# A change to a kernel

A Trainium2 kernel in raw Bass. Each change is traced through the code before it is run; then its result is given, and at the end why.

## The inputs

From the reference program:

~~~python
kernel_name = 'mk_recurrent_d1_jaxref_r4_28ca3b'
~~~

The reference program's inputs, by name, type and shape:

~~~text
L0_attn_input_tensor: float32 [2, 4096, 256]
L0_attn_Wx: float32 [512, 256]
L0_attn_Wz: float32 [512, 256]
L0_attn_conv_w: float32 [512, 1, 4]
L0_attn_conv_b: float32 [512]
L0_attn_Wb: float32 [512, 512]
L0_attn_Wc: float32 [512, 512]
L0_attn_Wdt: float32 [8, 512]
L0_attn_b_dt: float32 [8]
L0_attn_log_a: float32 [8]
L0_attn_d_param: float32 [8]
L0_attn_gn_w: float32 [512]
L0_attn_gn_b: float32 [512]
L0_attn_Wout: float32 [256, 512]
L0_ffn_Wr: float32 [256, 8]
L0_ffn_br: float32 [8]
L0_ffn_W_up: float32 [4, 256, 682]
L0_ffn_b_up: float32 [4, 682]
L0_ffn_W_down: float32 [8, 682, 256]
L0_ffn_b_down: float32 [8, 256]
~~~

## The kernel

This version passes the check below. Parts that the changes do not touch are left out, as marked.

~~~python
import math
from contextlib import ExitStack
import concourse.bass as bass
from concourse import mybir
F32 = mybir.dt.float32
F32R = mybir.dt.float32r
BF16 = mybir.dt.bfloat16
I32 = mybir.dt.int32
U32 = mybir.dt.uint32
ALU = mybir.AluOpType
ACT = mybir.ActivationFunctionType
AX = mybir.AxisListType
P = 128
BLK = 512
CH = BLK // P
# ... lines 16 to 20 left out
C_MID, C_HIGH, C_ONE = 1019, 1020, 1021
C_DOWN, C_DHIGH = 1022, 1023
# ... lines 23 to 25 left out
        self.B, self.L, self.D = x.shape
        self.INNER = wx.shape[1]
        self.KT = self.D // P
        self.MT = self.INNER // P
        self.H = rows.shape[2]
        self.HD = self.INNER // self.H
# ... lines 32 to 34 left out
        self.FT = self.F // P
        self.T = self.B * self.L
        self.NB = self.T // BLK
        self.NT = self.T // P
# ... lines 39 to 43 left out
        self.HC = self.HALF // P
# ... lines 45 to 53 left out
def phase_front(nc, s, t, x_blk, ins, block, sems):
    KT, MT, H, E, D = s.KT, s.MT, s.H, s.E, s.D
    NB, NT, GT, SEG = s.NB, s.NT, s.GT, s.SEG
# ... lines 57 to 59 left out
    EARLY = 2
# ... lines 61 to 63 left out
    with ExitStack() as ctx:
        def sem(name):
            return sems.enter_context(nc.semaphore(name))
        def sb(name, shape, dt=F32):
            return ctx.enter_context(nc.sbuf_tensor(name, shape, dt))
# ... lines 69 to 98 left out
        cst_loaded, wx_loaded, small_loaded = (sem(f"a_{n}_loaded") for n in ("cst", "wx", "small"))
        x_loaded = [sem(f"a_x_loaded{i}") for i in range(NX)]
        wx_hi_done, wx_lo_done = sem("a_wx_hi"), sem("a_wx_lo")
        stat_done, var_done, dev_done, inv_done, norm_step = (
            sem(f"a_{n}") for n in ("stat", "var", "dev", "inv", "norm_step"))
        xn_ready, xnT_ready, xn_hi_ready, xn_lo_ready = (
# ... lines 105 to 126 left out
        def _(dve):
            v = nc.vector
            done = [0]
            def stats(b, c):
# ... lines 131 to 135 left out
                n.then_inc(stat_done, 1)
                dve.wait_ge(stat_done, b + 1)
# ... lines 138 to 169 left out
            def lo_part(b, k):
                dve.wait_ge(xn_hi_ready, KT * b + k + 1)
                v.tensor_tensor(xn_lo[b % 2][:, k, :], ps_t[k][:, :], xn_hi[b % 2][:, k, :].bitcast(F32),
                                ALU.subtract).then_inc(xn_lo_ready, 1)
# ... lines 174 to 204 left out
            v.tensor_tensor(wx_lo[:, :, :], wx[:, :, :], wx_hi[:, :, :].bitcast(F32), ALU.subtract).then_inc(
# ... lines 206 to 235 left out
            def do(ins_, name=None):
                done[0] += 1
                ins_.then_inc(vec, 1)
                dve.wait_ge(vec, done[0])
                if name:
                    steps[name] = done[0]
# ... lines 242 to 281 left out
        def _(act):
            act.wait_ge(norm_step, 1)
            nc.scalar.activation(warm[:, 1:2], warm[:, 0:1], ACT.Sqrt)
            for dst, src in smalls:
                act.dma_start(dst, src).then_inc(small_loaded, 16)
# ... lines 287 to 291 left out
            def hi_part(b, k):
                act.wait_ge(xnT_ready, KT * b + k + 1)
# ... lines 294 to 386 left out
        def _(pool):
            def polish(g):
                lo, hi = GROUPS[g]
                n, cols, first = CH * (hi - lo), slice(CH * lo, CH * hi), 7 * (g - EARLY) + 4 * EARLY + 1
# ... lines 391 to 396 left out
                pool.wait_ge(norm_step, first + 3)
                gp.tensor_tensor(half[:, 0:n], sq[:, 0:n], var[:, 0:n], ALU.mult).then_inc(norm_step, 1)
                pool.wait_ge(norm_step, first + 4)
                gp.tensor_scalar(sq[:, 0:n], half[:, 0:n], -0.5, 1.5, ALU.mult, ALU.add).then_inc(norm_step, 1)
                pool.wait_ge(norm_step, first + 5)
                gp.tensor_tensor(rstd[:, cols], sq[:, 0:n], inv[:, cols], ALU.mult).then_inc(norm_step, 1)
                pool.wait_ge(norm_step, first + 6)
                gp.tensor_tensor(nmr[:, cols], neg[:, 0:n], rstd[:, cols], ALU.mult).then_inc(norm_step, 1)
                pool.wait_ge(norm_step, first + 7)
            def layer_norm(b):
# ... lines 407 to 410 left out
                if b >= 2:
                    pool.wait_ge(xnT_ready, KT * (b - 1))
# ... lines 413 to 424 left out
            for b in range(-1, NB - 1):
# ... lines 426 to 433 left out
                if b in W_AT:
# ... lines 435 to 437 left out
                    nc.gpsimd.tensor_tensor(t.wbc_lo[n][:, k, :], w_raw[i % 2],
                                            t.wbc_hi[n][:, k, :].bitcast(F32), ALU.subtract).then_inc(w_lo, 1)
                if b in X0_AT:
                    m = X0_AT.index(b)
                    pool.wait_ge(x0_hi, m + 1)
                    nc.gpsimd.tensor_tensor(t.x_lo[0][:, m, :], x0_raw[:, m, :], t.x_hi[0][:, m, :].bitcast(F32),
                                            ALU.subtract).then_inc(x0_lo, 1)
            for m in range(MT):
                pool.wait_ge(x1_hi, m + 1)
                nc.gpsimd.tensor_tensor(t.x_lo[1][:, m, :], x2[1][:, m, :], t.x_hi[1][:, m, :].bitcast(F32),
                                        ALU.subtract).then_inc(x1_lo, 1)
        @block.tensor
        def _(pe):
            def turn(b):
                pe.wait_ge(xn_ready, b + 1)
                for k in range(KT):
# ... lines 454 to 457 left out
                    mm.then_inc(xnT_ready, 1)
# ... lines 459 to 534 left out
            pe.matmul(ps_t[0][:, 0:NT * H], t.tri, flat, start=True, stop=True).then_inc(ten, 1)
            pe.matmul(ps_t[1][:, 0:NT * H], t.ones, flat, start=True, stop=True).then_inc(ten, 1)
# ... lines 537 to 552 left out
        def _(sp):
            def load_x(b):
                if b >= NX:
                    sp.wait_ge(xn_ready, b - NX + 1)
                sp.dma_start(xin[b % NX], x_blk[b]).then_inc(x_loaded[b % NX], 16)
# ... lines 558 to 568 left out
            sp.dma_start(t.cst[:, :], ins["const"]).then_inc(cst_loaded, 16)
# ... lines 570 to 595 left out
def scan_buffers(nc, s, t, ctx):
# ... lines 597 to 605 left out
    t.own = {n: ctx.enter_context(nc.sbuf_tensor(n, shape, F32)) for n, shape in own}
    t.own.update({n: ctx.enter_context(nc.sbuf_tensor(n, shape, I32)) for n, shape in whole_numbers})
    t.own["zero_b"] = ctx.enter_context(nc.sbuf_tensor("zero_b", [P, BLK], BF16))
def phase_scan(nc, s, t, block, sems, x):
    MT, H, HD, NB, NT = s.MT, s.H, s.HD, s.NB, s.NT
    E, LW, GT, SEG = s.E, s.LW, s.GT, s.SEG
# ... lines 612 to 615 left out
    SPAN = s.BPB * CH
    NX, NR = 3, 3
    assert NT == NB * CH == 64 and s.CAP == LO * LO and E % EG == 0 and 2 * ROUNDS == BITS and ROUNDS < SLOTS
    def sem(name):
        return sems.enter_context(nc.semaphore(name))
# ... lines 621 to 628 left out
    mix, x_dt, b_w, c_dec, state = (own[n] for n in ("mix", "x_dt", "b_w", "c_dec", "state"))
    ps_g, ps_y, ps_s, ps_xb, ps_r, ps_pb, ps_pc = (t.ps[0:2], t.ps[2], t.ps[3], t.ps[4], t.ps[5], t.ps[6],
                                                   t.ps[7])
    zero, chosen, tries, thr, delta, cand, part, kept, met, lim, lim2, counts, zero_b, lists, idx_f = (
        own[n] for n in ("zero", "chosen", "tries", "thr", "delta", "cand", "part", "kept", "met", "lim", "lim2",
                         "counts", "zero_b", "lists", "idx_f"))
# ... lines 635 to 650 left out
    dx_ready, stat_done = sem("b_dx"), sem("b_stat")
# ... lines 652 to 655 left out
    row_ready, exp_ready, mix_ready, y_mm, s_mm, y_ready, state_scaled, state_ready = (
        sem(f"b_{n}") for n in ("row", "exp", "mix", "ymm", "smm", "y", "sscaled", "state"))
    t.c_ready, t.g_ready, t.c_dec_ready, t.y_ready, t.x_turned, t.dx_ready, t.stat_done = (
        c_ready, g_ready, c_dec_ready, y_ready, x_turned, dx_ready, stat_done)
    t.lists_read, t.zero_stored, t.y_stored = lists_read, zero_stored, y_stored
    LAST = (NB - 1) * CH
# ... lines 662 to 666 left out
    def updates(g):
        return g - g // SPAN
# ... lines 669 to 671 left out
    def _(dve):
# ... lines 673 to 676 left out
        def do(ins, name=None):
            n[0] += 1
            ins.then_inc(sel_step, 1)
            dve.wait_ge(sel_step, n[0])
            if name:
                steps[name] = n[0]
# ... lines 683 to 689 left out
        def next_bits(i):
# ... lines 691 to 695 left out
            v.tensor_scalar(delta[:, :], met[:, :], t.cst[:, low:low + 1], None, ALU.mult).then_inc(bit_step, 1)
# ... lines 697 to 736 left out
        def list_slots(k):
            until(dve, tile_used, k - 1)
            for digit, ones, done in ((lo, one_lo, one_lo_done), (hi, one_hi, one_hi_done)):
                v.tensor_tensor(ones[k % 2][:, :, :].rearrange("p (a e) l -> p a e l", e=E),
                                digit[:, 2 * k:2 * k + 2, :].unsqueeze(3).to_broadcast([P, 2, E, LO]),
                                t.iota[:, 0:LO].unsqueeze(1).unsqueeze(1).to_broadcast([P, 2, E, LO]),
                                ALU.is_equal).then_inc(done, 1)
        def read_lists():
# ... lines 745 to 748 left out
                                      ALU.mult, ALU.add))
            for e4 in range(EG):
                for r in range(EG):
# ... lines 752 to 761 stand in the diff
            v.tensor_tensor(x_dt[:, :].rearrange("p (h n) -> p h n", h=H), x_heads, heads(t.dt, g),
                            ALU.mult).then_inc(x_dt_ready, 1)
            dve.wait_ge(exp_ready, g + 1)
            dve.wait_ge(g_ready, g + 1)
            for i in range(2):
# ... lines 767 to 772 stand in the diff
                dve.wait_ge(b_turned, updates(g) + 1)
                v.tensor_tensor(b_w[:, :].rearrange("p (h n) -> p h n", h=H), x_heads, heads(t.wst, g),
                                ALU.mult).then_inc(b_w_ready, 1)
            if g < ROUNDS:
                next_bits(g)
            if b:
                if c == 0:
                    dve.wait_ge(y_ready, g)
                v.bn_stats(t.ystat[:, b - 1, c, :], yb[(b - 1) % 2][:, c, :]).then_inc(stat_done, 1)
            if SLOTS <= g < SLOTS + CH:
# ... lines 783 to 805 stand in the diff
        high, low = (t.cst[:, C_BIT + i:C_BIT + BITS:2] for i in range(2))
        do(v.tensor_copy(tries[:, :, 0], low))
        do(v.tensor_copy(tries[:, :, 1], high))
        do(v.tensor_tensor(tries[:, :, 2], low, high, ALU.add))
# ... lines 810 to 817 stand in the diff
            until(sp, exp_ready, g - NR + 1)
            sp.dma_start(cum_row[g % NR][:, :, :], t.cum_dram[g].partition_broadcast(P)).then_inc(
                cum_loaded[g % NR], 16)
        def load_ecum(g):
            until(sp, c_dec_ready, g - 1)
            for a in range(2):
                sp.dma_start(ecum_row[g % 2][a * HD:(a + 1) * HD, :, :],
                             t.ecum_dram[g].rearrange("(m a) c -> a m c", a=2)[a].partition_broadcast(HD)
# ... lines 826 to 847 left out
        for g in range(NT):
# ... lines 849 to 851 left out
            if c == 1 and b:
                sp.wait_ge(y_ready, CH * b)
# ... lines 854 to 857 left out
            if c == 2:
                sp.dma_start(t.ffn_blk[b], zero[:, :, :].to_broadcast([P, CH, s.D])).then_inc(zero_stored, 16)
# ... lines 860 to 867 left out
        sp.wait_ge(y_ready, NT)
        sp.dma_start(t.y_dram[NB - 1], yb[(NB - 1) % 2][:, :, :]).then_inc(y_stored[(NB - 1) % 2], 16)
    t.y_last = yb[(NB - 1) % 2]
    @block.gpsimd
    def _(pool):
# ... lines 873 to 877 left out
        def lo_part(b, m):
            pool.wait_ge(x_hi_ready, parts(b, m))
            nc.gpsimd.tensor_tensor(x_lo[b % 2][:, m, :], x2[b % NX][:, m, :], x_hi[b % 2][:, m, :].bitcast(F32),
                                    ALU.subtract).then_inc(x_lo_ready, 1)
# ... lines 882 to 891 left out
        def scale_x(b, m):
# ... lines 893 to 898 left out
            if b >= 2:
                pool.wait_ge(stat_done, MT * (b - 2) + m + 1)
# ... lines 901 to 904 left out
        def list_values(k):
# ... lines 906 to 911 left out
            nc.gpsimd.tensor_scalar(val_lo[k % 2][:, :, 1, :], one_lo[k % 2][:, :, :],
                                    t.cst[:, C_PIDX:C_PIDX + 1], 0.0, ALU.mult, ALU.add).then_inc(val_done, 1)
# ... lines 914 to 970 left out
    def _(pe):
# ... lines 972 to 1036 left out
        for g in range(NT):
            b, c = g // CH, g % CH
            cols = slice(c * P, (c + 1) * P)
            first, last = g % SPAN == 0, g % SPAN == SPAN - 1
# ... lines 1041 to 1083 left out
            if not last:
                until(pe, state_ready, updates(g))
                pe.wait_ge(b_w_ready, updates(g) + 1)
# ... lines 1087 to 1091 left out
                mm.then_inc(s_mm, 1)
            if not first:
                pe.wait_ge(state_ready, updates(g))
# ... lines 1095 to 1103 left out
def expert_parts(nc, s, t, ctx, sems, ins):
    MT, KT, FT, F, HC, NH, E, GS, HALF = s.MT, s.KT, s.FT, s.F, s.HC, s.NH, s.E, s.GS, s.HALF
    NG = 3
    x = Tiles()
    def sem(name):
        return sems.enter_context(nc.semaphore(name))
    def sb(name, shape, dt=F32):
        return ctx.enter_context(nc.sbuf_tensor(name, shape, dt))
# ... lines 1112 to 1115 left out
    up_hi, up_lo, mid, mid_hi, mid_lo = [], [], [], [], []
# ... lines 1117 to 1127 left out
    low, share = sb("mid_lo0", [P, 3, HALF], F32R), sb("share", [P, HALF])
# ... lines 1129 to 1132 left out
    t.moments = sb("moments", [P, 2, s.B, MT])
# ... lines 1134 to 1138 left out
    xg.append(sb("xg2", [P, HC, s.ROW]))
# ... lines 1140 to 1142 left out
    dn_raw.append(sb("dn_raw1", [P, FT, s.D]))
    dn_hi.append(sb("dn_hi1", [P, FT, s.D], F32R))
    dn_lo = [sb(f"dn_lo{i}", [P, FT - 1, s.D], F32R) for i in range(2)]
    ob = [sb(f"ob{i}", [P, HC, s.D]) for i in range(2)]
    for part, k, name in ((mid_hi, FT, "mid_hi1"), (mid_lo, FT - 1, "mid_lo1")):
        a = sb(name, [P, k, HALF], F32R)
        part.append([a[:, f, :] for f in range(k)])
    t.wo_lo = sb("wo_lo", [P, MT, s.D], F32R)
# ... lines 1151 to 1156 stand in the diff
    x.passes = passes = [(u, u // NH, u % NH) for u in range(E * NH)]
    up_loaded, dn_loaded = ([sem(f"f_{n}_loaded{i}") for i in range(2)] for n in ("up", "dn"))
    up_hi_ready, up_lo_ready, dn_hi_ready, dn_lo_ready, dn_share = (
# ... lines 1160 to 1162 left out
    up_mm, mid_ready, mid_hi_ready, mid_lo_ready, dn_mm, out_ready = (
        sem(f"f_{n}") for n in ("up_mm", "mid", "midh", "midl", "dn_mm", "out"))
    shared, gate_copied = sem("f_shared"), sem("f_gate")
    added = [sem(f"f_added{i}") for i in range(2)]
    x.up_hi_ready, x.up_lo_ready, x.dn_hi_ready, x.dn_lo_ready, x.dn_share, x.shared = (
        up_hi_ready, up_lo_ready, dn_hi_ready, dn_lo_ready, dn_share, shared)
    x.up_loaded, x.dn_loaded, x.gathered, x.added, x.gate_copied, x.turned = (
        up_loaded, dn_loaded, gathered, added, gate_copied, turned)
    x.up_mm, x.mid_ready, x.mid_hi_ready, x.mid_lo_ready, x.dn_mm, x.out_ready, x.xg_lo_ready = (
        up_mm, mid_ready, mid_hi_ready, mid_lo_ready, dn_mm, out_ready, xg_lo_ready)
    def load_up(sp, g):
# ... lines 1174 to 1178 left out
        if g >= 2:
            sp.wait_ge(mid_ready, NH * FT * GS * (g - 1))
        sp.dma_start(t.b_up[g % 2][:, :], ins["bup"][g]).then_inc(up_loaded[g % 2], 16)
    def load_down(sp, e):
# ... lines 1183 to 1185 left out
        elif e == 1:
            sp.wait_ge(t.y_ready, s.NT)
# ... lines 1188 to 1190 left out
    def gather(pool, u, e, h):
# ... lines 1192 to 1210 left out
    def split_up_hi(act, g):
# ... lines 1212 to 1214 left out
        elif g >= 2:
            act.wait_ge(up_mm, NH * FT * GS * (g - 1))
        nc.scalar.activation(up_hi[g % 2][:, :, :], up_raw[:, :, :], ACT.Copy).then_inc(up_hi_ready, 1)
    def split_up_lo(eng, engine, g):
        eng.wait_ge(up_hi_ready, g + 1)
        engine.tensor_tensor(up_lo[g % 2][:, :, :], up_raw[:, :, :], up_hi[g % 2][:, :, :].bitcast(F32),
                             ALU.subtract).then_inc(up_lo_ready, 1)
    def token_hi(act, u):
        if u == 0:
            act.wait_ge(t.c_ready, MT * (s.NB - 1))
        for k in range(KT):
            act.wait_ge(turned, KT * u + k + 1)
            if u >= 2:
                act.wait_ge(up_mm, FT * (u - 1))
            nc.scalar.activation(xg_hi[u % 2][:, k, :], ps_t(u)[k][:, :], ACT.Copy).then_inc(xg_hi_ready, 1)
    def token_lo(dve, u):
        for k in range(KT):
# ... lines 1232 to 1237 stand in the diff
        for k in range(KT):
            if u:
                pe.wait_ge(xg_lo_ready, KT * (u - 1) + k + 1)
            for c in range(HC):
                mm = pe.transpose(ps_t(u)[k][:, c * P:(c + 1) * P], xg[q][:, c, k * P:(k + 1) * P], t.ident)
            mm.then_inc(turned, 1)
    def up(pe, u, e, slices=range(FT)):
# ... lines 1245 to 1248 left out
        for f in slices:
            n = u * FT + f
            if n == 0:
                pe.wait_ge(t.lists_read, 16)
            elif n == 1:
                pe.wait_ge(xg_lo_ready, 2 * KT)
            elif n >= 3:
                pe.wait_ge(mid_ready, n - 2)
            i = 0
            for k in range(KT):
                for wgt, a in ((up_hi[w], xg_hi[q]), (up_lo[w], xg_hi[q]), (up_hi[w], xg_lo[q])):
                    mm = pe.matmul(ps_u[n % 3][:, :], wgt[:, k, f * P:(f + 1) * P], a[:, k, :],
# ... lines 1261 to 1284 stand in the diff
    out_w_loaded, out_w_hi = sem("f_wo"), sem("f_woh")
    steps = {}
    @block.vector
    def _(dve):
        v = nc.vector
        n = [0]
        def do(ins_, name=None):
            n[0] += 1
            ins_.then_inc(vec, 1)
            dve.wait_ge(vec, n[0])
            if name:
                steps[name] = n[0]
        def norm_moments():
            half = [t.ystat[:, :, :, k].rearrange("p (a b) m -> p a m b", a=B) for k in (1, 2, 4, 5)]
            do(v.tensor_tensor(g0[:, :, :, :], half[0], half[2], ALU.add))
            do(v.tensor_reduce(n0[:, :, :].unsqueeze(3), g0[:, :, :, :], AX.X, ALU.add))
            do(v.tensor_scalar(mean_c[:, :, :], n0[:, :, :], 0.5 / BPB, None, ALU.mult))
            mb = mean_c[:, :, :].unsqueeze(3).to_broadcast([P, B, MT, BPB])
            do(v.tensor_tensor(g0[:, :, :, :], half[0], mb, ALU.subtract))
            do(v.tensor_tensor(g1[:, :, :, :], half[2], mb, ALU.subtract))
            do(v.tensor_tensor(g2[:, :, :, :], g0[:, :, :, :], g0[:, :, :, :], ALU.mult))
            do(v.tensor_tensor(g3[:, :, :, :], g1[:, :, :, :], g1[:, :, :, :], ALU.mult))
            do(v.tensor_tensor(g0[:, :, :, :], g2[:, :, :, :], g3[:, :, :, :], ALU.add))
            do(v.tensor_tensor(g1[:, :, :, :], half[1], half[3], ALU.add))
            do(v.scalar_tensor_tensor(g2[:, :, :, :].rearrange("p a m b -> p (a m b)"),
                                      g0[:, :, :, :].rearrange("p a m b -> p (a m b)"), float(BLK // 2),
                                      g1[:, :, :, :].rearrange("p a m b -> p (a m b)"), ALU.mult, ALU.add))
            do(v.tensor_reduce(n1[:, :, :].unsqueeze(3), g2[:, :, :, :], AX.X, ALU.add))
            do(v.tensor_scalar(var_c[:, :, :], n1[:, :, :], 1.0 / s.L, None, ALU.mult))
            do(v.tensor_copy(moments[:, 0, :, :], mean_c[:, :, :]))
            do(v.tensor_tensor(n0[:, :, :], mean_c[:, :, :], mean_c[:, :, :], ALU.mult))
# ... lines 1316 to 1323 stand in the diff
        def norm_affine_end():
            dve.wait_ge(dev_ready, 1)
# ... lines 1326 to 1329 left out
            wide = [w[:, :].unsqueeze(1).to_broadcast([P, B, MT]) for w in (t.gnw, t.gnb)]
            do(v.tensor_tensor(scale[:, :, :], n1[:, :, :], wide[0], ALU.mult))
            do(v.tensor_tensor(n0[:, :, :], moments[:, 0, :, :], scale[:, :, :], ALU.mult))
            do(v.tensor_tensor(shift[:, :, :], wide[1], n0[:, :, :], ALU.subtract))
        def split_down(e):
            q = e % 2
            dve.wait_ge(x.dn_hi_ready, e + 1)
            v.tensor_scalar(dn_raw[q][:, FT - 1, :], dn_raw[q][:, FT - 1, :], mask_down, None, ALU.mult).then_inc(
                x.dn_share, 1)
            v.tensor_tensor(dn_lo[q][:, :, :], dn_raw[q][:, 0:FT - 1, :], dn_hi[q][:, 0:FT - 1, :].bitcast(F32), ALU.subtract)
            dve.wait_ge(x.dn_share, e + 1)
            v.scalar_tensor_tensor(dn_hi[q][:, FT - 1, :], dn_hi[q][:, FT - 1, :].bitcast(F32), mask_dhigh,
                                   dn_raw[q][:, FT - 1, :], ALU.mult, ALU.add).then_inc(x.dn_lo_ready, 1)
        def weigh(u, c):
            q, i = u % 2, u * HC + c
            if u >= 2 and c == 0:
                dve.wait_ge(added[q], 16 * HC * (u // 2))
# ... lines 1347 to 1369 stand in the diff
                v.tensor_tensor(low[:, :, :], raw[:, :, :], high[:, :, :].bitcast(F32), ALU.subtract).then_inc(
                    o.w_lo, 1)
        def gate(u):
            q, e = u % 2, u // NH
            if u >= 2:
# ... lines 1375 to 1399 stand in the diff
                if c == 0 and h == NH - 1 and e + 1 < E:
# ... lines 1401 to 1407 stand in the diff
            if u == len(passes) // 2:
                split_out()
        o.group_norm(dve, v, 0)
        o.xn_lo(dve, 1)
        for c in range(HC):
            weigh(last, c)
        o.group_norm(dve, v, 1)
    @block.sync
    def _(sp):
        for e in range(1, E):
            if e % GS == 0:
                x.load_up(sp, e // GS)
# ... lines 1420 to 1425 stand in the diff
    def _(pool):
        def scatter(u, e, h):
            q = u % 2
            if h == 0 and e:
                for k in range(2):
                    pool.wait_ge(added[k], 16 * HC * ((u + 1 - k) // 2))
            for c in range(HC):
                pool.wait_ge(out_ready, HC * u + c + 1)
                pool.indirect_dma_start(
                    out=t.ffn_dram, out_offset=bass.IndirectOffsetOnAxis(
                        ap=t.idx[:, e, h * HC + c:h * HC + c + 1], axis=0),
                    in_=ob[q][:, c, :], in_offset=None, compute_op=ALU.add).then_inc(added[q], 16)
# ... lines 1438 to 1444 left out
    def _(act):
        def split_down(e):
            act.wait_ge(x.dn_loaded[e % 2], 16 * (e // 2 + 1))
            if e == 0:
                act.wait_ge(t.x_turned, s.NT)
                act.wait_ge(t.dx_ready, NB)
            elif e >= 2:
                act.wait_ge(dn_mm, HC * NH * (e - 1))
            nc.scalar.activation(dn_hi[e % 2][:, :, :], dn_raw[e % 2][:, :, :], ACT.Copy).then_inc(x.dn_hi_ready, 1)
# ... lines 1454 to 1457 left out
        for u, e, h in passes:
            for f in range(FT):
                i = u * FT + f
                act.wait_ge(x.up_mm, i + 1)
                if i >= 3:
                    act.wait_ge(mid_lo_ready, i - 2)
                nc.scalar.activation(mid[i % 3], ps_u[i % 3][:, :], ACT.Silu,
                                     bias=t.b_up[(e // GS) % 2][:, f:f + 1]).then_inc(mid_ready, 1)
            if u == 0:
                split_down(0)
                continue
            if u < last:
                x.token_hi(act, u + 1)
# ... lines 1471 to 1477 stand in the diff
                split_down(e + 1)
            if (u + 2) % (GS * NH) == 0 and u < last - 1:
                x.split_up_hi(act, (u + 2) // (GS * NH))
# ... lines 1481 to 1483 left out
    def _(pe):
        def down(u, e):
            q, w = u % 2, e % 2
            pe.wait_ge(mid_lo_ready, FT * (u + 1))
# ... lines 1488 to 1496 stand in the diff
                    for k, (a, wgt) in enumerate(((mid_hi[q], dn_hi[w]), (mid_lo[q], dn_hi[w]),
                                                  (mid_hi[q], dn_lo[w]))):
                        pe.matmul(ps_d[i % 3][:, 0:s.D], a[f][:, cs], wgt[:, f, :], start=(f == 0 and k == 0),
                                  stop=False)
                mm = pe.matmul(ps_d[i % 3][:, 0:s.D], mid_hi[q][FT - 1][:, cs], dn_hi[w][:, FT - 1, :],
                               start=False, stop=True)
                mm.then_inc(dn_mm, 1)
        x.up(pe, 0, 0, range(FIRST, FT))
        for u, e, h in passes[1:]:
            x.up(pe, u, e)
            if u < last:
# ... lines 1508 to 1517 stand in the diff
        down(*passes[-1][0:2])
def output_parts(nc, s, t, ctx, sems, x):
    KT, MT, NB, HC, FT, E = s.KT, s.MT, s.NB, s.HC, s.FT, s.E
    NU = len(x.passes)
    o = Tiles()
    def sem(name):
        return sems.enter_context(nc.semaphore(name))
    def sb(name, shape, dt=F32):
        return ctx.enter_context(nc.sbuf_tensor(name, shape, dt))
# ... lines 1527 to 1530 left out
    o.oc, o.fc = pair("oc", tokens), pair("fc", tokens)
# ... lines 1532 to 1534 left out
    o.xc = pair("xc", tokens)
# ... lines 1536 to 1542 left out
    o.xnT_ready, o.xn_hi_ready, o.xn_lo_ready, o.z_ready, o.normed = (
        sem(f"c_{n}") for n in ("xnT", "xnh", "xnl", "z", "normed"))
    def turn(pe, b):
# ... lines 1546 to 1549 left out
        for k in range(KT):
# ... lines 1551 to 1554 left out
            mm.then_inc(o.xnT_ready, 1)
    def xn_hi(act, b):
        if b >= 2:
            act.wait_ge(o.z_ready, MT * (b - 1))
        for k in range(KT):
            act.wait_ge(o.xnT_ready, KT * b + k + 1)
            nc.scalar.activation(o.xn_hi_[b % 2][:, k, :], o.ps_t[k][:, :], ACT.Copy).then_inc(o.xn_hi_ready, 1)
    def xn_lo(dve, b):
        for k in range(KT):
            dve.wait_ge(o.xn_hi_ready, KT * b + k + 1)
            nc.vector.tensor_tensor(o.xn_lo_[b % 2][:, k, :], o.ps_t[k][:, :], o.xn_hi_[b % 2][:, k, :].bitcast(F32),
                                    ALU.subtract).then_inc(o.xn_lo_ready, 1)
# ... lines 1567 to 1572 left out
    o.turn, o.xn_hi, o.xn_lo, o.group_norm = turn, xn_hi, xn_lo, group_norm
    return o
def phase_output(nc, s, t, block, sems, x, o, x_blk, out_blk):
    KT, MT, NB, HC, FT = s.KT, s.MT, s.NB, s.HC, s.FT
    NU = len(x.passes)
    def sem(name):
        return sems.enter_context(nc.semaphore(name))
    w_hi, w_lo, wz_hi, wz_lo = t.wo_hi, t.wo_lo, t.wz_hi, t.wz_lo
    xn, xn_hi, xn_lo, yc, zs, xc, fc, gh, gl, oc = (
        o.xn, o.xn_hi_, o.xn_lo_, o.yc, o.zs, o.xc, o.fc, o.gh, o.gl, o.oc)
    ps_z, ps_o = o.ps_z, o.ps_o
    normed, z_ready, xn_lo_ready, xnT_ready = o.normed, o.z_ready, o.xn_lo_ready, o.xnT_ready
    loaded = [sem(f"c_loaded{i}") for i in range(2)]
    zs_ready, gate_ready, gated, hi_ready, lo_ready, mm_done, mul_done, sum_done = (
        sem(f"c_{n}") for n in ("zs", "gate", "gated", "hi", "lo", "mm", "mul", "sum"))
    out_stored = [sem(f"c_out{i}") for i in range(2)]
    @block.vector
    def _(dve):
        v = nc.vector
        def gate_parts(b):
            p = b % 2
            for m in range(MT + 1):
# ... lines 1595 to 1598 left out
                if m:
# ... lines 1600 to 1602 left out
                    v.tensor_tensor(gl[p][:, m - 1, :], yc[p][:, m - 1, :], gh[p][:, m - 1, :].bitcast(F32),
                                    ALU.subtract).then_inc(lo_ready, 1)
        gate_parts(0)
        for b in range(NB):
# ... lines 1607 to 1611 left out
            dve.wait_ge(gate_ready, b + 1)
            if b >= 2:
                dve.wait_ge(out_stored[p], 16 * (b // 2))
# ... lines 1615 to 1620 stand in the diff
            p = b % 2
            if b == 0:
                act.wait_ge(x.mid_lo_ready, FT * NU)
                act.wait_ge(x.dn_mm, HC * (NU - 1))
            elif b == 1:
                act.wait_ge(x.gate_copied, NU)
                act.wait_ge(x.up_mm, FT * NU)
# ... lines 1628 to 1639 left out
        for b in range(NB):
# ... lines 1641 to 1645 left out
            act.wait_ge(loaded[p], 32 * (b // 2 + 1))
            nc.scalar.activation(fc[p][:, :, :], fc[p][:, :, :], ACT.Silu).then_inc(gate_ready, 1)
    @block.gpsimd
    def _(pool):
        for b in range(NB):
# ... lines 1651 to 1658 stand in the diff
            p = b % 2
            pe.wait_ge(xn_lo_ready, KT * (b + 1))
            if b == 0:
                pe.wait_ge(o.w_lo, 2)
                pe.wait_ge(x.mid_ready, FT * NU)
# ... lines 1664 to 1674 left out
        for b in range(NB):
# ... lines 1676 to 1680 left out
            pe.wait_ge(lo_ready, MT * (b + 1))
            if b == 0:
                pe.wait_ge(x.out_ready, HC * NU)
            for c in range(CH):
                if b:
                    pe.wait_ge(mul_done, CH * (b - 1) + c + 1)
# ... lines 1687 to 1693 left out
    @block.sync
    def _(sp):
        def load_xn(b):
# ... lines 1697 to 1710 stand in the diff
        sp.wait_ge(x.up_lo_ready, s.E // s.GS)
        for b in range(2):
            load_xn(b)
        for q in range(2):
            sp.wait_ge(t.y_stored[q], 16 * (NB // 2))
        sp.wait_ge(x.turned, KT * (NU - 2))
        sp.wait_ge(x.gate_copied, NU - 2)
# ... lines 1718 to 1739 stand in the diff
    x_blk = x_d.rearrange("b (i c p) d -> (b i) p c d", c=CH, p=P)
    t = Tiles()
    def dram(name, shape):
# ... lines 1743 to 1747 left out
    t.cum_dram = dram("cum_dram", [s.NT, s.H, P])
    t.ecum_dram = dram("ecum_dram", [s.NT, s.H, P])
    t.ffn_blk = t.ffn_dram.rearrange("(i c p) d -> i p c d", c=CH, p=P)
    t.xn_blk = t.rows_dram[:, 0:s.D].rearrange("(i c p) d -> i p c d", c=CH, p=P)
    with ExitStack() as ctx:
        def sb(name, shape, dt=F32):
            return ctx.enter_context(nc.sbuf_tensor(name, shape, dt))
        t.ps = [ctx.enter_context(nc.psum_tensor(f"ps{i}", [P, 512], F32)) for i in range(8)]
        t.cst = sb("cst", [P, C_END])
# ... lines 1757 to 1763 left out
        t.headavg = t.cst[:, C_HEAD:C_HEAD + P]
# ... lines 1765 to 1767 left out
        t.dec = sb("dec", [P, s.NT, s.MT])
        t.gates = sb("gates", [P, s.NT, s.E])
        t.idx = sb("idx", [P, s.E, s.LW], U32)
        t.ystat = sb("ystat", [P, s.NB, s.MT, 6])
# ... lines 1772 to 1774 left out
        with ExitStack() as sems, ExitStack() as shared, ExitStack() as scan, ExitStack() as later, ExitStack() as last:
            def both(name, shape, dt=F32):
                return shared.enter_context(nc.sbuf_tensor(name, shape, dt))
            def sem(name):
                return sems.enter_context(nc.semaphore(name))
# ... lines 1780 to 1788 left out
            phase_front(nc, s, t, x_blk, ins, block, sems)
# ... lines 1790 to 1794 left out
            o = output_parts(nc, s, t, last, sems, x)
# ... lines 1796 to 1798 left out
            phase_output(nc, s, t, block, sems, x, o, x_blk,
                         outs["out"].rearrange("b (i c p) d -> (b i) p c d", c=CH, p=P))
def shape_constants(T, E, F):
# ... lines 1802 to 1819 left out
    last = F - (-(-F // P) - 1) * P
# ... lines 1821 to 1828 left out
def lay_out(v):
# ... lines 1830 to 1835 left out
    F = a["W_down"].shape[1]
# ... lines 1837 to 1877 left out
~~~

## The check

Each version is built for the chip and then run in the instruction-level simulator with its race detector on. The run must end, and the outputs must be finite and agree with the reference within bounds. A version can fail by a data race, a semaphore race, a deadlock, NaN or inf, wrong values, a read of memory that it has not written, or a refusal by the build. The simulator fills memory that was never written with NaN and refuses most reads of bytes that still belong to an earlier tile.

## Change 1, to the kernel above

~~~diff
--- before.py
+++ after.py
@@ -752,10 +752,24 @@
                     v.tensor_copy(t.idx[r * LO:(r + 1) * LO, e4:E:EG, :],
                                   idx_f[e4 * LO:(e4 + 1) * LO, :, e4 % 2, r * LW:(r + 1) * LW]).then_inc(
                         lists_read, 1)
+        def update(g):
+            first, last = g % SPAN == 0, g % SPAN == SPAN - 1
+            added = ps_s[:, 0:MT * HD].rearrange("p (m n) -> p m n", m=MT)
+            if first:
+                dve.wait_ge(s_mm, updates(g) + 1)
+                v.tensor_copy(state[:, :, :], added).then_inc(state_ready, 1)
+            elif not last:
+                dve.wait_ge(state_ready, updates(g))
+                v.tensor_tensor(state[:, :, :], state[:, :, :],
+                                t.dec[:, g:g + 1, :].rearrange("p a m -> p m a").to_broadcast([P, MT, HD]),
+                                ALU.mult).then_inc(state_scaled, 1)
+                dve.wait_ge(state_scaled, updates(g) - g // SPAN)
+                dve.wait_ge(s_mm, updates(g) + 1)
+                v.tensor_tensor(state[:, :, :], added, state[:, :, :], ALU.add).then_inc(state_ready, 1)
         def chunk(g):
             b, c = g // CH, g % CH
             cols = slice(c * P, (c + 1) * P)
-            first, last = g % SPAN == 0, g % SPAN == SPAN - 1
+            last = g % SPAN == SPAN - 1
             until(dve, s_mm, updates(g))
             dve.wait_ge(x_turned, g + 1)
             x_heads = ps_xb[:, :].rearrange("p (h n) -> p h n", h=H)
@@ -767,6 +781,8 @@
                 v.tensor_tensor(mix[:, 4 * i:4 * i + 4, :],
                                 ps_g[i][:, :].rearrange("p (h n) -> p h n", h=4),
                                 decay[g % 2][:, 4 * i:4 * i + 4, :], ALU.mult).then_inc(mix_ready, 1)
+            if g:
+                update(g - 1)
             if LIST0 <= g < LIST1:
                 list_slots(g - LIST0)
             if not last:
@@ -783,23 +799,16 @@
                 slots(c)
             elif g == LIST1 + 1:
                 read_lists()
+            if LAST <= g < LAST + 2:
+                x.token_lo(dve, c)
+            elif g >= LAST:
+                for f in ((0, 1), (2,))[c - 2]:
+                    x.middle(dve, 0, f)
             dve.wait_ge(y_mm, g + 1)
             if c == 0:
                 dve.wait_ge(dx_ready, b + 1)
             v.tensor_tensor(yb[b % 2][:, :, cols], ps_y[:, :].rearrange("p (m n) -> p m n", m=MT),
                             yb[b % 2][:, :, cols], ALU.add).then_inc(y_ready, 1)
-            added = ps_s[:, 0:MT * HD].rearrange("p (m n) -> p m n", m=MT)
-            if first:
-                dve.wait_ge(s_mm, updates(g) + 1)
-                v.tensor_copy(state[:, :, :], added).then_inc(state_ready, 1)
-            elif not last:
-                dve.wait_ge(state_ready, updates(g))
-                v.tensor_tensor(state[:, :, :], state[:, :, :],
-                                t.dec[:, g:g + 1, :].rearrange("p a m -> p m a").to_broadcast([P, MT, HD]),
-                                ALU.mult).then_inc(state_scaled, 1)
-                dve.wait_ge(state_scaled, updates(g) - g // SPAN)
-                dve.wait_ge(s_mm, updates(g) + 1)
-                v.tensor_tensor(state[:, :, :], added, state[:, :, :], ALU.add).then_inc(state_ready, 1)
         dve.wait_ge(t.front_sca, 8)
         v.memset(zero_b[:, :], 0.0).then_inc(zero_b_ready, 1)
         do(v.memset(thr[:, :], 0))
@@ -810,8 +819,6 @@
         count(0)
         for g in range(NT):
             chunk(g)
-            if LAST <= g < LAST + 2:
-                x.token_lo(dve, g - LAST)
     @block.sync
     def _(sp):
         def load_cum(g):
@@ -1151,6 +1158,7 @@
     x.mid, x.mid_hi, x.mid_lo, x.share, x.xg, x.xg_hi, x.ob = mid, mid_hi, mid_lo, share, xg, xg_hi, ob
     x.up_raw, x.up_hi, x.up_lo, x.dn_raw, x.dn_hi, x.dn_lo = up_raw, up_hi, up_lo, dn_raw, dn_hi, dn_lo
     ps_u, ps_d = t.ps[5:8], t.ps[2:5]
+    mask_mid, mask_high, mask_one = (t.cst[:, c:c + 1] for c in (C_MID, C_HIGH, C_ONE))
     def ps_t(u):
         return t.ps[6:8] if u < 2 else t.ps[0:2]
     x.ps_u, x.ps_d, x.NG = ps_u, ps_d, NG
@@ -1232,6 +1240,23 @@
             dve.wait_ge(xg_hi_ready, KT * u + k + 1)
             nc.vector.tensor_tensor(xg_lo[u % 2][:, k, :], ps_t(u)[k][:, :], xg_hi[u % 2][:, k, :].bitcast(F32),
                                     ALU.subtract).then_inc(xg_lo_ready, 1)
+    def middle(dve, u, f):
+        q, i = u % 2, u * FT + f
+        dve.wait_ge(mid_ready, i + 1)
+        if u >= 2 and f == 0:
+            dve.wait_ge(dn_mm, HC * (u - 1))
+        if f < FT - 1:
+            nc.vector.tensor_copy(mid_hi[q][f], mid[i % 3]).then_inc(mid_hi_ready, 1)
+            dve.wait_ge(mid_hi_ready, i + 1)
+            nc.vector.tensor_tensor(mid_lo[q][f], mid[i % 3], mid_hi[q][f].bitcast(F32), ALU.subtract).then_inc(
+                mid_lo_ready, 1)
+        else:
+            nc.vector.tensor_copy(mid_hi[q][f], mid[i % 3]).then_inc(mid_hi_ready, 1)
+            nc.vector.tensor_scalar(share[:, :], mid[i % 3], mask_mid, mask_one, ALU.mult, ALU.add).then_inc(shared, 1)
+            dve.wait_ge(mid_hi_ready, i + 1)
+            dve.wait_ge(shared, u + 1)
+            nc.vector.scalar_tensor_tensor(mid_hi[q][f], mid_hi[q][f].bitcast(F32), mask_high, share[:, :],
+                                   ALU.mult, ALU.add).then_inc(mid_lo_ready, 1)
     def turn(pe, u):
         q = u % NG
         pe.wait_ge(gathered[q], 16 * HC * (u // NG + 1))
@@ -1261,24 +1286,25 @@
                                    start=(i == 0), stop=(i == 3 * KT - 1))
                     i += 1
             mm.then_inc(up_mm, 1)
-    x.load_up, x.load_down, x.gather, x.split_up_hi, x.split_up_lo, x.token_hi, x.token_lo, x.turn, x.up = (
-        load_up, load_down, gather, split_up_hi, split_up_lo, token_hi, token_lo, turn, up)
+    x.load_up, x.load_down, x.gather, x.split_up_hi, x.split_up_lo, x.token_hi, x.token_lo, x.middle, x.turn, x.up = (
+        load_up, load_down, gather, split_up_hi, split_up_lo, token_hi, token_lo, middle, turn, up)
     return x
 def phase_experts(nc, s, t, block, sems, x, o, ins):
     MT, B, BPB, NB = s.MT, s.B, s.BPB, s.NB
     KT, FT, HC, NH, E, GS = s.KT, s.FT, s.HC, s.NH, s.E, s.GS
-    FIRST = 5
+    FIRST, DONE = 5, 3
+    STATS, MOMENTS, AFFINE = 1, 2, 3
+    READ = HC * (AFFINE - 1) + 2
     def sem(name):
         return sems.enter_context(nc.semaphore(name))
-    mask_mid, mask_high, mask_one, mask_down, mask_dhigh = (
-        t.cst[:, c:c + 1] for c in (C_MID, C_HIGH, C_ONE, C_DOWN, C_DHIGH))
+    mask_down, mask_dhigh = (t.cst[:, c:c + 1] for c in (C_DOWN, C_DHIGH))
     n0, n1, n2, n3, n4, mean_c, var_c = t.norm_n
     g0, g1, g2, g3 = t.norm_g
     moments, scale, shift = t.moments, t.scale, t.shift
     passes, last = x.passes, x.passes[-1][0]
     mid, mid_hi, mid_lo, share, ob = x.mid, x.mid_hi, x.mid_lo, x.share, x.ob
     dn_raw, dn_hi, dn_lo, ps_u, ps_d = x.dn_raw, x.dn_hi, x.dn_lo, x.ps_u, x.ps_d
-    ps_m = ps_d[2]
+    ps_m = ps_d[READ % 3][:, 0:2 * B * MT]
     mid_ready, mid_hi_ready, mid_lo_ready, dn_mm, out_ready, added = (
         x.mid_ready, x.mid_hi_ready, x.mid_lo_ready, x.dn_mm, x.out_ready, x.added)
     vec, dev_ready, mom_ready = sem("f_vec"), sem("f_dev"), sem("f_mom")
@@ -1316,8 +1342,7 @@
             do(v.tensor_tensor(moments[:, 1, :, :], n0[:, :, :], var_c[:, :, :], ALU.add), "moments")
         def norm_affine():
             dve.wait_ge(mom_ready, 1)
-            do(v.tensor_copy(moments[:, :, :, :], ps_m[:, 0:2 * B * MT].rearrange("p (k a m) -> p k a m", k=2, a=B)),
-               "moments_read")
+            do(v.tensor_copy(moments[:, :, :, :], ps_m.rearrange("p (k a m) -> p k a m", k=2, a=B)), "moments_read")
             do(v.tensor_tensor(n0[:, :, :], moments[:, 0, :, :], moments[:, 0, :, :], ALU.mult))
             do(v.tensor_tensor(n1[:, :, :], moments[:, 1, :, :], n0[:, :, :], ALU.subtract))
             do(v.tensor_scalar(n2[:, :, :], n1[:, :, :], EPS, None, ALU.add), "var")
@@ -1347,23 +1372,6 @@
             dve.wait_ge(dn_mm, i + 1)
             v.tensor_scalar(ob[q][:, c, :], ps_d[i % 3][:, 0:s.D], t.gate_col[q][:, c, :], None,
                             ALU.mult).then_inc(out_ready, 1)
-        def middle(u, f):
-            q, i = u % 2, u * FT + f
-            dve.wait_ge(mid_ready, i + 1)
-            if u >= 2 and f == 0:
-                dve.wait_ge(dn_mm, HC * (u - 1))
-            if f < FT - 1:
-                v.tensor_copy(mid_hi[q][f], mid[i % 3]).then_inc(mid_hi_ready, 1)
-                dve.wait_ge(mid_hi_ready, i + 1)
-                v.tensor_tensor(mid_lo[q][f], mid[i % 3], mid_hi[q][f].bitcast(F32), ALU.subtract).then_inc(
-                    mid_lo_ready, 1)
-            else:
-                v.tensor_copy(mid_hi[q][f], mid[i % 3]).then_inc(mid_hi_ready, 1)
-                v.tensor_scalar(share[:, :], mid[i % 3], mask_mid, mask_one, ALU.mult, ALU.add).then_inc(x.shared, 1)
-                dve.wait_ge(mid_hi_ready, i + 1)
-                dve.wait_ge(x.shared, u + 1)
-                v.scalar_tensor_tensor(mid_hi[q][f], mid_hi[q][f].bitcast(F32), mask_high, share[:, :],
-                                       ALU.mult, ALU.add).then_inc(mid_lo_ready, 1)
         def split_out():
             dve.wait_ge(out_w_hi, 2)
             for raw, high, low in ((t.wo_raw, t.wo_hi, t.wo_lo), (t.wz_raw, t.wz_hi, t.wz_lo)):
@@ -1375,25 +1383,25 @@
                 dve.wait_ge(out_ready, HC * (u - 1))
             v.tensor_copy(t.gate_col[q][:, :, :], x.xg[u % x.NG][:, :, s.D + e:s.D + e + 1]).then_inc(
                 x.gate_copied, 1)
-        dve.wait_ge(t.y_ready, s.NT)
-        for m in range(MT):
-            v.bn_stats(t.ystat[:, NB - 1, m, :], t.y_last[:, m, :]).then_inc(t.stat_done, 1)
+        def last_stats():
+            dve.wait_ge(t.y_ready, s.NT)
+            for m in range(MT):
+                v.bn_stats(t.ystat[:, NB - 1, m, :], t.y_last[:, m, :]).then_inc(t.stat_done, 1)
         gate(0)
         gate(1)
         for u, e, h in passes:
             for f in range(FT):
-                middle(u, f)
+                if (u, f) >= (0, DONE):
+                    x.middle(dve, u, f)
             if u == 0:
-                dve.wait_ge(t.stat_done, MT * NB)
-                norm_moments()
+                split_down(0)
                 dve.wait_ge(t.zero_stored, 16 * NB)
-                split_down(0)
                 continue
             if u < last:
                 x.token_lo(dve, u + 1)
             else:
                 o.xn_lo(dve, 0)
-            if u == 1:
+            if u == AFFINE:
                 norm_affine()
             for c in range(HC):
                 weigh(u - 1, c)
@@ -1401,7 +1409,12 @@
                     split_down(e + 1)
                 if c == 1 and (u + 2) % (GS * NH) == 0 and u < last - 1:
                     x.split_up_lo(dve, v, (u + 2) // (GS * NH))
-            if u == 1:
+            if u == STATS:
+                last_stats()
+            elif u == MOMENTS:
+                dve.wait_ge(t.stat_done, MT * NB)
+                norm_moments()
+            elif u == AFFINE:
                 norm_affine_end()
             if u < last:
                 gate(u + 1)
@@ -1420,6 +1433,7 @@
             x.load_down(sp, e)
             if e == 2:
                 sp.wait_ge(t.y_stored[1], 16 * (NB // 2))
+                sp.wait_ge(t.stat_done, MT * NB)
                 for raw, w in ((t.wo_raw, ins["wout"]), (t.wz_raw, ins["wz"])):
                     sp.dma_start(raw[:, :, :], w.rearrange("(k p) n -> p k n", p=P)).then_inc(out_w_loaded, 16)
     @block.gpsimd
@@ -1471,7 +1485,7 @@
             else:
                 for b in range(2):
                     o.xn_hi(act, b)
-            if u == 1:
+            if u == AFFINE:
                 act.wait_ge(vec, steps["var"])
                 nc.scalar.activation(n3[:, :, :], n2[:, :, :], ACT.Sqrt).then_inc(dev_ready, 1)
             if h == NH - 1 and e + 1 < E:
@@ -1488,9 +1502,11 @@
             pe.wait_ge(x.dn_lo_ready, e + 1)
             for c in range(HC):
                 i = u * HC + c
-                if i == 2:
+                if i == 0:
+                    pe.wait_ge(t.y_ready, s.NT)
+                if i == READ:
                     pe.wait_ge(vec, steps["moments_read"])
-                elif i >= 3:
+                if i >= 3:
                     pe.wait_ge(out_ready, i - 2)
                 cs = slice(c * P, (c + 1) * P)
                 for f in range(FT - 1):
@@ -1508,10 +1524,10 @@
                 x.turn(pe, u + 1)
             else:
                 o.turn(pe, 0)
-            if u == 1:
+            if u == AFFINE:
                 pe.wait_ge(vec, steps["moments"])
-                pe.wait_ge(t.y_ready, s.NT)
-                pe.matmul(ps_m[:, 0:2 * B * MT], t.headavg, moments[:, :, :, :].rearrange("p k a m -> p (k a m)"),
+                pe.wait_ge(out_ready, READ - 2)
+                pe.matmul(ps_m[:, :], t.headavg, moments[:, :, :, :].rearrange("p k a m -> p (k a m)"),
                           start=True, stop=True).then_inc(mom_ready, 1)
             down(u - 1, passes[u - 1][1])
         o.turn(pe, 1)
@@ -1615,6 +1631,9 @@
             for c in range(CH):
                 dve.wait_ge(mm_done, CH * b + c + 1)
                 v.tensor_tensor(oc[p][:, c, :], ps_o[c][:, 0:s.D], fc[p][:, c, :], ALU.mult).then_inc(mul_done, 1)
+                if b == NB - 1:
+                    dve.wait_ge(mul_done, CH * b + c + 1)
+                    v.tensor_tensor(oc[p][:, c, :], oc[p][:, c, :], xc[p][:, c, :], ALU.add).then_inc(sum_done, 1)
     @block.scalar
     def _(act):
         def gate_parts(b):
@@ -1651,8 +1670,9 @@
             p = b % 2
             if b + 2 < NB:
                 o.group_norm(pool, nc.gpsimd, b + 2)
-            pool.wait_ge(mul_done, CH * (b + 1))
-            nc.gpsimd.tensor_tensor(oc[p][:, :, :], oc[p][:, :, :], xc[p][:, :, :], ALU.add).then_inc(sum_done, 1)
+            if b < NB - 1:
+                pool.wait_ge(mul_done, CH * (b + 1))
+                nc.gpsimd.tensor_tensor(oc[p][:, :, :], oc[p][:, :, :], xc[p][:, :, :], ALU.add).then_inc(sum_done, 1)
     @block.tensor
     def _(pe):
         def project_z(b):
@@ -1697,14 +1717,10 @@
             sp.dma_start(xn[b % 2][:, :, :], t.xn_blk[b]).then_inc(o.xn_loaded[b % 2], 16)
         def load_y(b):
             sp.dma_start(yc[b % 2][:, :, :], t.y_dram[b]).then_inc(o.y_loaded[b % 2], 16)
-        def load_late(b):
-            for dst, src in ((xc, x_blk[b]), (fc, t.ffn_blk[b])):
-                sp.dma_start(dst[b % 2][:, :, :], src).then_inc(loaded[b % 2], 16)
-        def reload_early(b):
-            sp.wait_ge(xnT_ready, KT * (b - 1))
-            load_xn(b)
-            sp.wait_ge(lo_ready, MT * (b - 1))
-            load_y(b)
+        def load_x(b):
+            sp.dma_start(xc[b % 2][:, :, :], x_blk[b]).then_inc(loaded[b % 2], 16)
+        def load_ffn(b):
+            sp.dma_start(fc[b % 2][:, :, :], t.ffn_blk[b]).then_inc(loaded[b % 2], 16)
         def store(b):
             sp.wait_ge(sum_done, b + 1)
             sp.dma_start(out_blk[b], oc[b % 2][:, :, :]).then_inc(out_stored[b % 2], 16)
@@ -1718,22 +1734,32 @@
         load_y(1)
         sp.wait_ge(x.dn_mm, HC * (NU - 2))
         load_y(0)
+        sp.wait_ge(xnT_ready, KT)
+        load_xn(2)
         sp.wait_ge(x.dn_mm, HC * (NU - 1))
         sp.wait_ge(x.mid_lo_ready, FT * NU)
+        for b in range(2):
+            load_x(b)
         for k in range(2):
             sp.wait_ge(x.added[k], 16 * HC * NU // 2)
         for b in range(2):
-            load_late(b)
-        for b in range(NB):
-            if b == 0:
-                reload_early(2)
+            load_ffn(b)
+        for b in range(NB - 1):
+            if b + 2 < NB:
+                sp.wait_ge(lo_ready, MT * (b + 1))
+                load_y(b + 2)
             if b + 3 < NB:
-                reload_early(b + 3)
+                sp.wait_ge(xnT_ready, KT * (b + 2))
+                load_xn(b + 3)
             store(b)
             if b + 2 < NB:
-                load_late(b + 2)
+                load_x(b + 2)
+                load_ffn(b + 2)
+        for c in range(CH):
+            sp.wait_ge(sum_done, NB + c)
+            sp.dma_start(out_blk[NB - 1][:, c, :], oc[(NB - 1) % 2][:, c, :]).then_inc(out_stored[(NB - 1) % 2], 16)
         for p in range(2):
-            sp.wait_ge(out_stored[p], 16 * (NB // 2))
+            sp.wait_ge(out_stored[p], 16 * (NB // 2 + p * (CH - 1)))
 def build(nc, ins, outs):
     x_d = ins["x"]
     s = Shapes(x_d, ins["wx"], ins["rows"], ins["wdn"], ins["wup"])
~~~

### Trace

1. Hunks in order.
 - Scan DVE: the state update leaves the end of `chunk(g)` and becomes `update(g - 1)` inside chunk g (`state`, `ps_s`, `s_mm`, `state_ready`, `state_scaled`).
 - Scan DVE: `token_lo(0/1)` moves ahead of the `y_mm` wait; `middle(0, 0..2)` enters chunks LAST+2 and LAST+3 (`mid`, `mid_hi`, `mid_lo`).
 - `middle` moves to `expert_parts`, with its masks.
 - Experts: `STATS`, `MOMENTS`, `AFFINE` = 1, 2, 3; `ps_m` becomes `ps_d[READ % 3]`; `last_stats` runs later; `split_down(0)` precedes the `zero_stored` wait.
 - SP: `stat_done` wait before the `wo_raw`/`wz_raw` loads. ACT: sqrt at `AFFINE`. PE: waits on `y_ready`, `out_ready`, `moments_read`.
 - Output: for b = NB-1 DVE adds `xc` per c and increments `sum_done`; the pool adds only for b < NB-1; SP loads are reordered; the last block is stored in CH pieces.

2. State update. `updates(g) = g - g // SPAN`. Chunk 0 makes no update. Chunk 1 runs `update(0)`: it waits `s_mm` >= 1 and copies, so `state_ready` = 1. PE at g = 1 needs `updates(1)` = 1, which this gives. At position p of span j the scaled count is j(SPAN-2)+p, equal to `updates(g) - g // SPAN`. Chunk 63 runs `update(62)`; 63 is the last of its span and needs none. Can the write of `state` overtake PE's read for g-1? DVE passed `dve.wait_ge(y_mm, g)` in chunk g-1, so no. The new position is before `b_w` of g, and `s_mm` for g-1 needs only `b_w` of g-1, so no cycle appears in the printed lines.

3. Early `token_lo` and `middle`. Chunk 62 waits `mid_ready` 1 and 2, chunk 63 waits 3. These need PE's `up` for f = 0..2 before PE waits for mix 63 or `y_ready` 63, and ACT to reach its expert loop. PE lines 1041–1083 and the scan ACT lines are left out, so the placement cannot be checked. `mid_lo0` has three slices of its own; where `mid_hi` 0 lies is left out. `mid_hi_ready` and `mid_lo_ready` keep counting i+1 in order on one engine, and the expert loop skips exactly f < 3 of u = 0.

4. Group norm. PSUM is 512 wide per `ps_u`, which suggests HC = 4 and READ = 10, bank `ps_d[1]`. Its previous user is i = 7. PE waits `out_ready` >= READ-2 = 8, which is the evacuation of i = 7. The next writer i = 10 waits `moments_read`. The general form holds for any HC: READ-3 is the previous user, released by `out_ready` READ-2. DVE does `norm_moments` at u = 2, after `weigh(1, ·)`; PE uses it at u = 3; `norm_affine` precedes `weigh(2, ·)`. No cycle.

5. `last_stats`. It reads `t.y_last` at the end of u = 1; the new `stat_done` MT*NB wait holds back the `wo_raw` load that follows. DVE reaches u = 1's end without data from e = 2, so that wait is met. `weigh(0)` at u = 1 still follows the `zero_stored` wait, so scatters follow zeroing. PE's `i == 0` wait for `y_ready` protects bank 2.

6. SP loads in the output phase. `loaded[p]` still gets 16 from x and 16 from ffn, and ACT waits 32*(b//2+1). Load b+2 follows `store(b)`, so fills cannot mix. `load_y(b+2)` waits `lo_ready` MT*(b+1), the old threshold; `load_xn(b+3)` waits `xnT_ready` KT*(b+2), the old threshold. Pool's `group_norm(2)` gets its y in iteration 0 before `store(0)`. The layout of `xc` against `ob` is left out.

7. Final store counts. With NT = 64 and CH = 4, NB = 16. `out_stored[1]` gets 7 whole stores plus 4 pieces, 11*16; the wait is 16*(8+3). This agrees.

8. `sum_done`, now with two incrementing engines. Pool: `if b < NB - 1: pool.wait_ge(mul_done, CH * (b + 1))` then the add with `.then_inc(sum_done, 1)`, 15 increments for b = 0..14. DVE: four increments at b = 15. SP: `store(14)` waits `sum_done` >= 15; the pieces wait 16, 17, 18, 19. Does anything hold DVE's first increment until the pool's 15th?
 - DVE's add at b = 15, c = 0 follows `mul_done` 61 (CH*15+1).
 - That multiply needs `mm_done` 61; PE's matmul needs `mul_done` CH*14+1 = 57, the multiply of block 14, c = 0.
 - It needs `gate_ready` 16, so `loaded[1]` at 256; those loads follow `store(13)`, which waits `sum_done` >= 14, so the pool's b = 13 add.
 - It needs `out_stored[1]` >= 16*7, completion of `store(13)`.
 - None of these names the pool's add of block 14, which itself starts only at `mul_done` 60.
 DVE lines 1607–1611 are left out; the printed chain has no wait on that add.

9. Concrete schedule. After `mul_done` = 60 the pool adds all of `oc[0][:, :, :]`, CH*D elements per partition, while DVE multiplies and adds one CH-th of that size for c = 0 of block 15. The Trainium skill's GPSIMD page gives two-input elementwise work on GPSIMD about twice the DVE's time, so DVE's increment can well land first. Then `sum_done` is 14 + 1 = 15 with block 14 unfinished. `store(14)` is released and reads `oc[0]` while the pool is writing it. The wait for 15 can be met by either engine's increment, and the later piece waits are off by one in the same way.

10. Weighing. The hidden placements of step 3 leave a possible deadlock or aliasing, but nothing printed shows one. The fault of steps 8 and 9 is in printed lines: two unordered engines increment `sum_done`, and SP's wait for 15 cannot tell which one filled it. The data race on `oc[0]` is its consequence. The forecast is a semaphore race on `sum_done` at the last blocks of the output phase.

Verdict before the run: it fails with a semaphore race (chance of passing: 10 in 100).

### Result

The version failed with a semaphore race.

~~~text
SemaphoreRace: DVE (I-16427) increments semaphore 250:c_sum from 15 to 16 and is not ordered after SP (I-18574)'s wait for it >= 15, which can be met by Pool (I-16975) (incremented it to 15) and also by this update: on hardware the wait may pass after either.
~~~

## Trying a fix

Steps 8 and 9 found it. The wait for 15 is SP's `store(14)`; Pool's add of block 14 raised `sum_done` to 15, and DVE's first piece raised it to 16. DVE's increment must follow Pool's fifteenth; a wait before DVE's add supplies that order without another semaphore.

~~~diff
--- before.py
+++ after.py
@@ -1634,4 +1634,5 @@
                 if b == NB - 1:
                     dve.wait_ge(mul_done, CH * b + c + 1)
+                    dve.wait_ge(sum_done, b)
                     v.tensor_tensor(oc[p][:, c, :], oc[p][:, c, :], xc[p][:, c, :], ALU.add).then_inc(sum_done, 1)
     @block.scalar
~~~

At b = 15 DVE now waits for `sum_done` >= 15, which only Pool's fifteen adds can give, so its increments to 16 through 19 follow all that `store(14)` counted. Pool's last add needs `mul_done` 60, given before block 15, so no cycle arises. Counts and space stay unchanged. The remaining risk is a hidden fault, such as the earlier `load_x` if `xc` shares bytes with `ob`; the run got far, so passing is likely. Chance of passing: 88 in 100.

The patched version passed the check.

The pass confirms that ordering DVE after Pool's fifteenth increment cures the race in the simulator; the patched version was not run on a chip.

"must follow Pool's fifteenth" is too strong: a separate semaphore for DVE's pieces would also do.

The patch gives up an overlap: DVE's block-15 adds, and the multiplies after the first, wait for Pool's block-14 add, though they write `oc[1]` and Pool writes `oc[0]`.

## Why change 1 failed

An increment that a wait did not count is safe if ordered after that wait or after the increments it counted. The message says that the first order is missing and that DVE's update can itself meet the wait, so the second is missing too, and the left-out DVE lines supply neither. Before this change Pool alone raised `sum_done`.

By the code a chip could be harmed: `store(14)` could read `oc[0]` while Pool is still adding, so output rows could be stored without `xc` (not run).

The trace in hindsight. The forecast was right. Step 8 decided it, by following each wait in front of DVE's first add of block 15, and step 9 gave the harmful order.

Step 2 is false in "needs only `b_w` of g-1": PE also has `until(pe, state_ready, updates(g))`, which the updates up to `update(g - 2)`, earlier in chunk g-1, meet, so no cycle follows.

Step 9 is false in "the later piece waits are off by one in the same way": Pool gives at most 15, so a count of 16 + c needs at least c + 1 DVE adds, and each piece is complete.

Step 3 is false for f = 2: chunk 63 writes mix 63 before `middle(0, 2)`, and `y_ready` 63 comes from chunk 62, so PE could run that `up` after both waits.

The doubts of step 3 rested on left-out lines, step 4's HC = 4 on an inference from the width of `ps_u`. The message answers step 8's doubt about the left-out DVE lines, in that DVE's update too can meet SP's wait, so nothing holds it behind Pool's fifteenth increment; the pass of the patched version settles step 3's deadlock doubt for the simulator.

To carry over. When part of a loop's work moves to another engine but keeps the old semaphore, check for each wait whether an increment that it does not count can come before those that it counts; if that increment is ordered neither after the wait nor after the counted increments, add one of these orders, or give the new engine its own semaphore.
